# A change to a kernel

A Trainium2 kernel in Tile for eight cores. Each change is traced through the code before it is run; then its result is given, and at the end why.

## The inputs

From the reference program:

~~~python
kernel_name = 'mk_decoder_preln_d1_seqx_r8_921ffb'
~~~

The reference program's inputs, by name, type and shape, before any split over the cores:

~~~text
x: bfloat16 [16, 256, 128]
ctx_1024: bfloat16 [16, 1601, 128]
L0_attn_Wq: bfloat16 [128, 128]
L0_attn_bq: bfloat16 [128]
L0_attn_Wk: bfloat16 [128, 128]
L0_attn_bk: bfloat16 [128]
L0_attn_Wv: bfloat16 [128, 128]
L0_attn_bv: bfloat16 [128]
L0_attn_Wo: bfloat16 [128, 128]
L0_attn_bo: bfloat16 [128]
L0_xattn_prefix_k: bfloat16 [10, 128]
L0_xattn_prefix_v: bfloat16 [10, 128]
L0_ffn_wg: bfloat16 [64, 128]
L0_ffn_shared_w1: bfloat16 [768, 128]
L0_ffn_shared_w2: bfloat16 [128, 384]
L0_ffn_expert_w1: bfloat16 [64, 768, 128]
L0_ffn_expert_w2: bfloat16 [64, 128, 384]
~~~

## The kernel

This version passes the check below.

~~~python
from contextlib import ExitStack
import numpy as np
import ml_dtypes
from concourse import mybir
import concourse.bass as bass
from concourse.kernels.custom_comms.mesh import (
    tile_mesh_allgather_device,
    tile_mesh_alltoall_device,
)
BF = mybir.dt.bfloat16
F16 = mybir.dt.float16
F32 = mybir.dt.float32
I16 = mybir.dt.int16
I32 = mybir.dt.int32
ALU = mybir.AluOpType
ACT = mybir.ActivationFunctionType
AX = mybir.AxisListType
RG = [list(range(8))]
SHARD = ("core_a", "core_b", "hbm")
CAP = 160
def input_shard_spec():
    return {
        "x": (SHARD, None, None),
        "ctx_1024": (SHARD, None, None),
        "L0_ffn_expert_w1": (SHARD, None, None),
        "L0_ffn_expert_w2": (SHARD, None, None),
    }
def _consts():
    P = np.arange(128)
    ident = np.eye(128)
    upper = (P[:, None] <= P[None, :]).astype(np.float32)
    e, t = P // 32, P % 32
    same = e[:, None] == e[None, :]
    strict = (same & (t[:, None] < t[None, :])).astype(np.float32)
    incl = (same & (t[:, None] <= t[None, :])).astype(np.float32)
    causal = np.where(P[None, :] <= P[:, None], 0.0, -1e30)
    ones = np.ones((128, 128))
    tile128 = (t * 128.0 + 256.0)[:, None]
    cb = np.concatenate([ident, causal, ones, upper, strict, incl, tile128, tile128], 1)
    inv = 1.0 / 10000.0 ** (np.arange(0, 128, 2, dtype=np.float32) / 128)
    fr = np.repeat(np.arange(256, dtype=np.float32)[:, None] * inv[None], 2, -1)
    cos, sin = np.cos(fr).T, np.sin(fr).T
    sin = sin * np.where(P % 2 == 0, -1.0, 1.0)[:, None]
    ch = np.concatenate([cos, sin], 1)
    s = np.tile(P[:, None], (1, 5)).astype(np.float32)
    s[:, 4] = 128 + P % 32
    cf = np.concatenate([s, (e * 160.0)[:, None], (e[:, None] == np.arange(4)[None, :]) * 1.0], 1)
    return cb.astype(ml_dtypes.bfloat16), ch.astype(np.float16), cf.astype(np.float32)
def kernel(tc, ins, outs):
    E = mybir.EngineType
    with tc.manual_schedule(engines={E.DVE, E.PE, E.Activation}):
        _kernel(tc, ins, outs)
def _kernel(tc, ins, outs):
    E = mybir.EngineType
    nc = tc.nc
    out = outs[0]
    g = lambda n: ins["L0_" + n]
    x, ctx = ins["x"], ins["ctx_1024"]
    cb_np, ch_np, cf_np = _consts()
    cb_d = nc.inline_tensor(cb_np, name="cb_const")
    ch_d = nc.inline_tensor(ch_np, name="ch_const")
    cf_d = nc.inline_tensor(cf_np, name="cf_const")
    xall = nc.dram_tensor("xall", [4352, 192], F16)
    nc.scalar.preload_act_table_set("natural_log_exp_and_others")
    pid = nc.vector.partition_id()
    es = ExitStack()
    per = es.enter_context(tc.sbuf_pool(name="per", bufs=1))
    pre_cm = tc.sbuf_pool(name="pre", bufs=1)
    pre = pre_cm.__enter__()
    sp, aq, pq = nc.sync.dma_start, nc.scalar.dma_start, nc.gpsimd.dma_start
    V, S, T = nc.vector, nc.scalar, nc.tensor
    eps = per.tile([128, 1], F32, name="eps")
    scr = per.tile([128, 1], F32, name="scr")
    ident16 = per.tile([128, 128], F16, name="ident16")
    xb = per.tile([128, 2, 2, 128], BF, name="xb")
    ch = per.tile([128, 512], F16, name="ch")
    cb = per.tile([128, cb_np.shape[1]], BF, name="cb")
    cf = per.tile([128, cf_np.shape[1]], F32, name="cf")
    wq = per.tile([128, 4, 128], BF, name="wqkvo")
    wsw = per.tile([128, 2, 128], BF, name="wsw")
    bc = per.tile([128, 8], BF, name="bc")
    bcf = per.tile([128, 4], F32, name="bcf")
    bor = per.tile([1, 128], BF, name="bor")
    zrow = per.tile([1, 192], F16, name="zrow")
    va = [pre.tile([128, 13, 129], BF, name=f"va{b}") for b in range(2)]
    kl = [pre.tile([128, 128], BF, name=f"kl{b}") for b in range(2)]
    wgn = pre.tile([64, 128], BF, name="wgn")
    w1n = per.tile([128, 9, 2, 3, 128], BF, name="w1n")
    w2n = per.tile([128, 9, 384], BF, name="w2n")
    V.memset(eps[:], 1e-5)
    for b in range(2):
        V.memset(va[b][:, :, 128:129], 1.0)
    nc.gpsimd.memset(ident16[:], 0.0)
    nc.gpsimd.affine_select(
        out=ident16[:], in_=ident16[:], compare_op=ALU.not_equal, fill=1.0, base=0, pattern=[[-1, 128]], channel_multiplier=1)
    sp(out=xb[:, 0], in_=x[0, :, :].rearrange("(t p) c -> p t c", p=128))
    aq(out=wq[:, 0, :], in_=g("attn_Wq")[:, :])
    aq(out=wq[:, 1, :], in_=g("attn_Wk")[:, :])
    sp(out=xb[:, 1], in_=x[1, :, :].rearrange("(t p) c -> p t c", p=128))
    col = lambda n: g(n)[:].rearrange("(p o) -> p o", o=1)
    for i, n in enumerate(["attn_bq", "attn_bk"]):
        pq(out=bc[:, i : i + 1], in_=col(n))
        src = g(n)[:].rearrange("(p two) -> two p", two=2)
        dst = bc[:, 2 + i : 3 + i].rearrange("(p two) o -> two p o", two=2)
        for j in range(2):
            pq(out=dst[j], in_=src[1 - j].rearrange("(p o) -> p o", o=1))
    sp(out=ch[:], in_=ch_d[:, :])
    aq(out=wq[:, 2, :], in_=g("attn_Wv")[:, :])
    sp(out=cb[:], in_=cb_d[:, :])
    aq(out=wq[:, 3, :], in_=g("attn_Wo")[:, :])
    pq(out=bc[:, 4:5], in_=col("attn_bv"))
    pq(out=bor[:], in_=g("attn_bo")[:].rearrange("(o p) -> o p", o=1))
    for b in range(2):
        sp(out=va[b][0:65, 12, 0:128], in_=ctx[b, 1536:1601, :])
        sp(out=kl[b][0:65, :], in_=ctx[b, 1536:1601, :])
    for b in range(2):
        sp(out=va[b][:, 0:12, 0:128], in_=ctx[b, 0:1536, :].rearrange("(p j) c -> p j c", j=12))
        pq(out=kl[b][65:75, :], in_=g("xattn_prefix_k")[:, :])
        pq(out=va[b][65:75, 12, 0:128], in_=g("xattn_prefix_v")[:, :])
    sp(out=wgn[:], in_=g("ffn_wg")[:, :])
    sp(out=cf[:], in_=cf_d[:, :])
    sp(out=w1n[:, 8], in_=g("ffn_shared_w1")[:, :].rearrange("(a p f) h -> p a f h", a=2, p=128))
    sp(out=w2n[:, 8], in_=g("ffn_shared_w2")[:, :])
    for e in (0, 2, 4, 6, 1, 3, 5, 7):
        sp(out=w1n[:, e], in_=g("ffn_expert_w1")[e, :, :].rearrange("(a p f) h -> p a f h", a=2, p=128))
        if e == 0:
            sp(out=w2n[:, 0:8], in_=g("ffn_expert_w2")[:, :, :].rearrange("e h f -> h e f"))
    cosT, sinT = ch[:, 0:256], ch[:, 256:512]
    ident, causal, ones, upper, strict, incl = (cb[:, i * 128 : i * 128 + 128] for i in range(6))
    tile128 = cb[:, 768:770]
    s_k = lambda k: cf[:, k : k + 1]
    off160 = cf[:, 5:6]
    sel4 = cf[:, 6:10]
    M = per.tile([128, 2, 129], BF, name="M")
    iota_t = per.tile([128, 4096], I16, name="iota_t")
    iota_j = per.tile([128, 640], I16, name="iota_j")
    nc.gpsimd.memset(zrow[:], 0.0)
    pq(out=xall[128:129, :], in_=zrow[:])
    ps1_cm = tc.psum_pool(name="ps1", bufs=1)
    ps = ps1_cm.__enter__()
    NB = dict(S=3, B=2, C=1, T=2)
    def bk(tag, shape, dt=F32, name="bk"):
        return ps.tile(shape, dt, name=name, tag=tag, bufs=NB[tag])
    class Norm:
        def __init__(self, src, dst, name):
            n = len(src)
            self.src, self.dst, self.n = src, dst, n
            self.st = per.tile([128, n, 6], F32, name=name + "st")
            self.mv = per.tile([128, n, 2], F32, name=name + "mv")
            self.rs = per.tile([128, 2, n], F32, name=name + "rs")
        def stats(self, t):
            V.bn_stats(self.st[:, t, :], self.src[t])
            V.bn_aggr(self.mv[:, t, :], self.st[:, t, :])
        def rstd(self):
            S.activation(self.rs[:, 0, :], self.mv[:, :, 1], ACT.Ln, bias=eps[:])
            S.activation(self.rs[:, 1, :], self.rs[:, 0, :], ACT.Exp, scale=-0.5)
        def apply(self, t):
            V.tensor_scalar(
                out=self.dst[t], in0=self.src[t], scalar1=self.mv[:, t, 0:1], scalar2=self.rs[:, 1, t : t + 1],
                op0=ALU.subtract, op1=ALU.mult)
        def front(self):
            for t in range(self.n):
                V.bn_stats(self.st[:, t, :], self.src[t])
            for t in range(self.n):
                V.bn_aggr(self.mv[:, t, :], self.st[:, t, :])
            self.rstd()
        def back(self):
            for t in range(self.n):
                self.apply(t)
    kT = [pre.tile([128, 13 * 128], BF, name=f"kT{b}") for b in range(2)]
    wT = per.tile([128, 81 * 128], BF, name="wT")
    eidx = [8, 0, 2, 4, 6, 1, 3, 5, 7]
    w1T = lambda e, i: wT[:, (eidx.index(e) * 9 + i) * 128 : (eidx.index(e) * 9 + i + 1) * 128]
    w2T = lambda e, f: w1T(e, 6 + f)
    blocks = []
    for b in range(2):
        for j in range(13):
            if j < 12:
                blocks.append((kT[b], j * 128, va[b][:, j, 0:128], 128))
            else:
                blocks.append((kT[b], j * 128, kl[b][0:75, :], 75))
    for n, e in enumerate(eidx):
        for i in range(9):
            src = w1n[:, e, i // 3, i % 3, :] if i < 6 else w2n[:, e, :].rearrange("h (p f) -> h f p", f=3)[:, i - 6, :]
            blocks.append((wT, (n * 9 + i) * 128, src, 128))
    units = []
    for bl in blocks:
        if units and units[-1][0][0] is bl[0] and len(units[-1]) < 8:
            units[-1].append(bl)
        else:
            units.append([bl])
    pend = []
    def flush(eng):
        if pend:
            dst, o, w, tp = pend.pop()
            if eng is S:
                S.copy(dst[:, o : o + w], tp[:, 0:w])
            else:
                V.tensor_copy(dst[:, o : o + w], tp[:, 0:w])
    def fill(engs, alloc=None):
        for c in engs:
            flush(S if c == "S" else V)
            if units:
                u = units.pop(0)
                tp = alloc("U", [128, 1024], BF, "tp") if alloc else bk("T", [128, 1024], BF, "tp")
                w = 0
                for dst, o, src, kk in u:
                    T.transpose(tp[:, w : w + kk], src, ident[0:kk, 0:kk])
                    w += kk
                pend.append((u[0][0], u[0][1], w, tp))
    B2 = range(2)
    h1 = pre.tile([128, 4, 128], F16, name="h1")
    l1 = [Norm([xb[:, b, t, :] for t in B2], [h1[:, 2 * b + t, :] for t in B2], f"l1{b}") for b in B2]
    for b in B2:
        l1[b].front()
    d, s = (v.rearrange("p i (c two) -> p i c two", two=2) for v in (wsw[:], wq[:, 0:2, :]))
    S.copy(d[:, :, :, 0], s[:, :, :, 1])
    S.copy(d[:, :, :, 1], s[:, :, :, 0])
    for b in B2:
        l1[b].back()
    V.tensor_copy(bcf[:], bc[:, 0:4])
    hT = pre.tile([128, 512], F16, name="hT")
    for b in B2:
        hp = bk("CB"[b], [128, 256], F16, "hp")
        for t in B2:
            T.transpose(hp[:, t * 128 : (t + 1) * 128], h1[:, 2 * b + t, :], ident16[:])
        S.copy(hT[:, b * 256 : b * 256 + 256], hp[:])
    scale = 1.0 / float(np.sqrt(np.float32(128.0)))
    ra = [pre.tile([128, 2, 256], F16, name=f"ra{b}") for b in B2]
    rb = [pre.tile([128, 2, 256], F16, name=f"rb{b}") for b in B2]
    v = pre.tile([128, 4, 128], F16, name="v")
    pqu, pqs = {}, {}
    def rope_pe(b):
        o = slice(b * 256, b * 256 + 256)
        pqu[b], pqs[b] = bk("S", [128, 2, 256], F32, "pqu"), bk("SB"[b], [128, 2, 256], F32, "pqs")
        for dst, w in ((pqs[b], wsw), (pqu[b], wq)):
            for i in B2:
                T.matmul(dst[:, i, :], w[:, i, :], hT[:, o], start=True, stop=True)
        for i in B2:
            S.activation(ra[b][:, i, :], pqu[b][:, i, :], ACT.Identity, bias=bcf[:, i : i + 1])
    def rope_sin(b, i):
        V.scalar_tensor_tensor(
            out=rb[b][:, i, :], in0=pqs[b][:, i, :], scalar=bcf[:, 2 + i : 3 + i], in1=sinT, op0=ALU.add, op1=ALU.mult)
    def rope_cos(b):
        V.tensor_tensor(out=ra[b][:], in0=ra[b][:], in1=cosT.unsqueeze(1).to_broadcast([128, 2, 256]), op=ALU.mult)
    def rope_add(b):
        V.tensor_tensor(out=ra[b][:], in0=ra[b][:], in1=rb[b][:], op=ALU.add)
    def value():
        pv = bk("T", [128, 4, 128], F32, "pv")
        for t in range(4):
            T.matmul(pv[:, t, :], hT[:, t * 128 : (t + 1) * 128], wq[:, 2, :], start=True, stop=True)
        S.copy(v[:], pv[:])
    rope_pe(0)
    rope_pe(1)
    value()
    nc.gpsimd.tensor_copy(M[:, :, 128], tile128)
    nc.gpsimd.iota(iota_j[:, 0:512], pattern=[[160, 4], [1, 128]], base=0, channel_multiplier=0)
    nc.gpsimd.iota(iota_j[:, 512:640], pattern=[[160, 4], [1, 32]], base=128, channel_multiplier=0)
    for c in range(8):
        nc.gpsimd.iota(iota_t[:, c * 512 : c * 512 + 512], pattern=[[1, 512]], base=256 + c * 512, channel_multiplier=0)
    crow = pre.tile([128, 128], F32, name="crow")
    xc = pre.tile([128, 4, 128], F32, name="xc")
    def const_row():
        cps = bk("C", [128, 128], F32, "cps")
        T.matmul(cps[:], bc[:, 4:5].to_broadcast([128, 128]), wq[:, 3, :], start=True, stop=False)
        T.matmul(cps[:], ones[0:1, :], bor[:], start=False, stop=True)
        S.copy(crow[:], cps[:])
        for t in range(4):
            nc.gpsimd.tensor_tensor(out=xc[:, t, :], in0=xb[:, t // 2, t % 2, :], in1=crow[:], op=ALU.add)
    sums = per.tile([128, 2, 4], F32, name="sums")
    nm = per.tile([128, 2, 4], F32, name="nm")
    pr = [pre.tile([128, 384], F16, name=f"pr{b}") for b in B2]
    pT = [pre.tile([128, 384], F16, name=f"pT{b}") for b in B2]
    oT = [pre.tile([128, 256], F16, name=f"oT{b}") for b in B2]
    x1 = [per.tile([128, 2, 128], F32, name=f"x1_{b}") for b in B2]
    sc = {}
    hq = [pre.tile([128, 2, 128], F16, name=f"hq{b}") for b in B2]
    l2 = [Norm([x1[b][:, t, :] for t in B2], [hq[b][:, t, :] for t in B2], f"l2{b}") for b in B2]
    qT = [pre.tile([128, 256], F16, name=f"qT{b}") for b in B2]
    sls = (slice(0, 128), slice(128, 384))
    def scores(b):
        q, k = ra[b][:, 0, :], ra[b][:, 1, :]
        sc[b] = bk("B", [128, 384], F32, f"sc{b}")
        T.matmul(sc[b][:, 0:128], q[:, 0:128], k[:, 0:128], start=True, stop=False)
        T.matmul(sc[b][:, 0:128], ident, causal, start=False, stop=True)
        T.matmul(sc[b][:, 128:384], q[:, 128:256], k[:], start=True, stop=False)
        T.matmul(sc[b][:, 256:384], ident, causal, start=False, stop=True)
    def soft(b):
        for t, sl in enumerate(sls):
            V.tensor_reduce(out=nm[:, 0, 2 * b + t : 2 * b + t + 1], in_=sc[b][:, sl], axis=AX.X, op=ALU.max)
        V.tensor_scalar(
            out=nm[:, 1, 2 * b : 2 * b + 2], in0=nm[:, 0, 2 * b : 2 * b + 2], scalar1=-scale, scalar2=None, op0=ALU.mult)
        for t, sl in enumerate(sls):
            i = 2 * b + t
            S.activation(
                pr[b][:, sl], sc[b][:, sl], ACT.Exp, bias=nm[:, 1, i : i + 1], scale=scale, accum_out=sums[:, 0, i : i + 1])
    def ptrans(b):
        ptp = bk("S", [128, 384], F16, "ptp")
        for j in range(3):
            T.transpose(ptp[:, j * 128 : (j + 1) * 128], pr[b][:, j * 128 : (j + 1) * 128], ident16[:])
        V.tensor_copy(pT[b][:], ptp[:])
    def pvmul(b):
        op = bk("S", [128, 256], F32, "op")
        T.matmul(op[:], v[:, 2 * b, :], pT[b][:, 0:256], start=True, stop=False)
        T.matmul(op[:, 128:256], v[:, 2 * b + 1, :], pT[b][:, 256:384], start=False, stop=True)
        S.copy(oT[b][:], op[:])
        V.reciprocal(sums[:, 1, 2 * b : 2 * b + 2], sums[:, 0, 2 * b : 2 * b + 2])
    def oproj(b):
        pw = bk("S", [128, 2, 128], F32, "pw")
        for t in B2:
            T.matmul(pw[:, t, :], oT[b][:, t * 128 : (t + 1) * 128], wq[:, 3, :], start=True, stop=True)
        for t in B2:
            V.scalar_tensor_tensor(
                out=x1[b][:, t, :], in0=pw[:, t, :], scalar=sums[:, 1, 2 * b + t : 2 * b + t + 1], in1=xc[:, 2 * b + t, :],
                op0=ALU.mult, op1=ALU.add)
        l2[b].front()
    def query(b):
        l2[b].back()
        hp = bk("CB"[b], [128, 256], F16, "hp2")
        for t in B2:
            T.transpose(hp[:, t * 128 : (t + 1) * 128], hq[b][:, t, :], ident16[:])
        S.copy(qT[b][:], hp[:])
    rope_sin(0, 0)
    rope_sin(0, 1)
    rope_cos(0)
    rope_add(0)
    scores(0)
    fill("S")
    rope_sin(1, 0)
    rope_sin(1, 1)
    soft(0)
    rope_cos(1)
    rope_add(1)
    fill("S")
    scores(1)
    const_row()
    ptrans(0)
    soft(1)
    pvmul(0)
    ptrans(1)
    fill("S")
    oproj(0)
    pvmul(1)
    fill("S")
    query(0)
    oproj(1)
    fill("S")
    x2 = [per.tile([128, 2, 128], F32, name=f"x2_{b}") for b in B2]
    x2h = [per.tile([128, 2, 128], F16, name=f"x2h_{b}") for b in B2]
    dg = pre.tile([128, 4, 128], BF, name="dg")
    mx = per.tile([128, 4, 5], F32, name="mx")
    rd = per.tile([128, 4], F32, name="rd")
    xp = [pre.tile([128, 13, 128], F16, name=f"xp{u}") for u in range(4)]
    qu = lambda u: qT[u // 2][:, (u % 2) * 128 : (u % 2 + 1) * 128]
    po = {}
    sqt = {}
    def sq_pe(u, c):
        n = min(512, 1611 - c * 512)
        sqt[u, c] = bk("S", [128, 512], F32, "sq")
        T.matmul(sqt[u, c][:, 0:n], qu(u), kT[u // 2][:, c * 512 : c * 512 + n], start=True, stop=True)
    def sq_max(u, c):
        V.reduce_max(mx[:, u, c : c + 1], sqt[u, c][:, 0 : min(512, 1611 - c * 512)], axis=AX.X)
    def sq_end(u):
        V.tensor_reduce(out=mx[:, u, 4:5], in_=mx[:, u, 0:4], axis=AX.X, op=ALU.max, negate=True)
        V.tensor_scalar(out=dg[:, u, :], in0=ident, scalar1=mx[:, u, 4:5], scalar2=None, op0=ALU.mult)
    def sq(u, c):
        sq_pe(u, c)
        sq_max(u, c)
        if c == 3:
            sq_end(u)
    def sT(u, gi):
        j0 = gi * 4
        n = min(4, 13 - j0)
        kk = 128 if gi < 3 else 75
        s_ = bk("B", [128, 4, 128], F32, "sT")
        for j in range(j0, j0 + n):
            T.matmul(s_[0:kk, j - j0, :], kT[u // 2][:, j * 128 : j * 128 + kk], qu(u), start=True, stop=False)
            T.matmul(s_[0:kk, j - j0, :], ones[:, 0:kk], dg[:, u, :], start=False, stop=True)
        S.activation(xp[u][0:kk, j0 : j0 + n, :], s_[0:kk, 0:n, :], ACT.Exp)
    def pvx(u, gi):
        if gi == 0:
            po[u] = bk("C", [128, 129], F32, "po")
        j0 = gi * 4
        for j in range(j0, min(j0 + 4, 13)):
            kk = 128 if j < 12 else 75
            T.matmul(po[u][:], xp[u][0:kk, j, :], va[u // 2][0:kk, j, :], start=(j == 0), stop=(j == 12))
    def x2u(u):
        b, t = u // 2, u % 2
        V.reciprocal(rd[:, u : u + 1], po[u][:, 128:129])
        V.scalar_tensor_tensor(
            out=x2[b][:, t, :], in0=po[u][:, 0:128], scalar=rd[:, u : u + 1], in1=x1[b][:, t, :], op0=ALU.mult, op1=ALU.add)
    xs = per.tile([128, 4, 192], F16, name="xs")
    hT3 = per.tile([128, 512], F16, name="hT3")
    mk = per.tile([128, 4, 64], BF, name="mk")
    wgT = per.tile([128, 64], BF, name="wgT")
    x2T = per.tile([128, 512], F16, name="x2T")
    m8 = per.tile([128, 4, 8], F32, name="m8")
    nmx = per.tile([128, 4], F32, name="nmx")
    rep = per.tile([128, 4, 64], F32, name="rep")
    ex = per.tile([128, 4, 64], F32, name="ex")
    e8 = per.tile([128, 4, 8], F32, name="e8")
    den = per.tile([128, 2, 4], F32, name="den")
    l3 = [Norm([x2[b][:, t, :] for t in B2], [xs[:, 2 * b + t, 0:128] for t in B2], f"l3{b}") for b in B2]
    lp = {}
    def gate_pe(b):
        hp = bk("S", [128, 256], F16, "hp3")
        for t in B2:
            T.transpose(hp[:, t * 128 : (t + 1) * 128], xs[:, 2 * b + t, 0:128], ident16[:])
        S.copy(hT3[:, b * 256 : b * 256 + 256], hp[:])
    def gate_lp(b):
        lp[b] = bk("S", [128, 2, 64], F32, "lp")
        for t in B2:
            o = b * 256 + t * 128
            T.matmul(lp[b][:, t, :], hT3[:, o : o + 128], wgT[:], start=True, stop=True)
    def top8(b):
        r = slice(2 * b, 2 * b + 2)
        for t in B2:
            V.max(m8[:, 2 * b + t, :], lp[b][:, t, :])
        for t in B2:
            V.match_replace(rep[:, 2 * b + t, :], m8[:, 2 * b + t, :], lp[b][:, t, :], -3.0e38)
        V.tensor_tensor(out=mk[:, r, :], in0=rep[:, r, :], in1=lp[b][:], op=ALU.is_lt)
        V.tensor_scalar(out=nmx[:, r], in0=m8[:, r, 0], scalar1=-1.0, scalar2=None, op0=ALU.mult)
    def gexp(b):
        for t in B2:
            i = 2 * b + t
            S.activation(e8[:, i, :], m8[:, i, :], ACT.Exp, bias=nmx[:, i : i + 1], accum_out=den[:, 0, i : i + 1])
            S.activation(ex[:, i, :], lp[b][:, t, :], ACT.Exp, bias=nmx[:, i : i + 1])
    def gw(b):
        r = slice(2 * b, 2 * b + 2)
        V.tensor_scalar(out=den[:, 0, r], in0=den[:, 0, r], scalar1=1.1920929e-07, scalar2=None, op0=ALU.max)
        V.reciprocal(den[:, 1, r], den[:, 0, r])
        V.tensor_tensor(out=ex[:, r, :], in0=ex[:, r, :], in1=mk[:, r, :], op=ALU.mult)
        V.tensor_tensor(
            out=xs[:, r, 128:192], in0=ex[:, r, :], in1=den[:, 1, r].unsqueeze(2).to_broadcast([128, 2, 64]), op=ALU.mult)
    xv = xall[256:4352, :].rearrange("(r b t p) c -> b r t p c", r=8, b=2, t=2)
    def publish(b):
        tile_mesh_allgather_device(
            tc, xv[b], xs[:, 2 * b : 2 * b + 2, :], "R p t c -> S R t p c", replica_groups=RG, stream=f"h{b}")
    for c in range(4):
        sq_pe(0, c)
        sq_max(0, c)
        if c == 1:
            query(1)
    sq_end(0)
    for c in range(4):
        sq(1, c)
    fill("S")
    for gi in range(4):
        sT(0, gi)
        sq(2, gi)
    fill("S")
    for gi in range(4):
        sT(1, gi)
        if gi < 2:
            pvx(0, 2 * gi)
            pvx(0, 2 * gi + 1)
        if gi == 1:
            x2u(0)
        sq(3, gi)
    fill("S")
    tpg = bk("T", [128, 64], BF, "tpg")
    T.transpose(tpg[:], wgn[:], ident[0:64, 0:64])
    for gi in range(4):
        sT(2, gi)
        if gi < 2:
            pvx(1, 2 * gi)
            pvx(1, 2 * gi + 1)
        if gi == 1:
            x2u(1)
            l3[0].stats(0)
            l3[0].stats(1)
    sT(3, 0)
    sT(3, 1)
    for gi in range(4):
        pvx(2, gi)
    S.copy(wgT[:], tpg[:])
    l3[0].rstd()
    sT(3, 2)
    l3[0].back()
    sT(3, 3)
    x2u(2)
    l3[1].stats(0)
    gate_pe(0)
    for gi in range(4):
        pvx(3, gi)
    gate_lp(0)
    fill("S")
    x2u(3)
    l3[1].stats(1)
    l3[1].rstd()
    fill("S")
    top8(0)
    l3[1].back()
    gexp(0)
    gate_pe(1)
    fill("S")
    gw(0)
    publish(0)
    gate_lp(1)
    top8(1)
    snd = per.tile([128, 2, 128], BF, name="snd")
    cp = bk("S", [128, 2, 128], F32, "cp")
    for gg in B2:
        lm = mk[:].rearrange("p t (e g) -> p (t e) g", g=2)[:, :, gg]
        T.matmul(cp[:, gg, :], lm, upper, start=True, stop=True)
    V.tensor_copy(snd[:], cp[:])
    with tc.collective(replica_groups=RG, shared_outs=[M[:]], sems=1, stream="m") as cc:
        (recv,) = cc.sems
        inc = 0
        for gg in B2:
            inc += cc.remote_dma_broadcast_einops(
                M[:, gg, 0:128], snd[:, gg, :], remote_sem=recv, rearrange="R (t S e) f -> S (e R t) f", sizes=dict(t=4, e=4))
        cc.wait_inc(recv, inc, acquire=[M[:]])
    gexp(1)
    gw(1)
    publish(1)
    nc.scalar.activation(scr[:], eps[:], ACT.Silu)
    for b in B2:
        nc.gpsimd.tensor_copy(x2h[b][:], x2[b][:])
    fill("SVSS")
    while units or pend:
        fill("S")
    for b in B2:
        xt = bk("C", [128, 256], F16, "xt")
        for t in B2:
            T.transpose(xt[:, t * 128 : (t + 1) * 128], x2h[b][:, t, :], ident16[:])
        S.copy(x2T[:, b * 256 : b * 256 + 256], xt[:])
    ps1_cm.__exit__(None, None, None)
    pre_cm.__exit__(None, None, None)
    ps2 = es.enter_context(tc.psum_pool(name="ps2", bufs=1, reuse_waits="tile"))
    moe = es.enter_context(tc.sbuf_pool(name="moe", bufs=1, reuse_waits="tile"))
    NB2 = dict(Q=4, U=2, X=1, Y=1)
    def b2(tag, shape, dt=F32, name="b2"):
        return ps2.tile(shape, dt, name=name, tag=tag, bufs=NB2[tag])
    gs = moe.tile([128, 3, 512], BF, name="gs")
    rng = moe.tile([128, 2, 2], F32, name="rng")
    H = [moe.tile([128, 2, 640], BF, name=f"H{gg}") for gg in B2]
    idf = moe.tile([128, 10], F32, name="idf")
    idi = moe.tile([128, 10], I32, name="idi")
    wsl = moe.tile([128, 10], F32, name="wsl")
    ST = moe.tile([128, 12, 2, 1024], BF, name="ST")
    xg = moe.tile([128, 10, 192], F16, name="xg")
    XT = [moe.tile([128, 4, 160], F16, name=f"XT{gg}") for gg in B2]
    GT = [moe.tile([128, 3, 4, 160], BF, name=f"GT{gg}") for gg in B2]
    Yw = moe.tile([128, 10, 128], BF, name="Yw")
    sup = {}
    def shared_up(f):
        a, c = b2("U", [128, 512], name="sa"), b2("U", [128, 512], name="sc2")
        T.matmul(c[:], w1T(8, 3 + f), hT3[:], start=True, stop=True)
        T.matmul(a[:], w1T(8, f), hT3[:], start=True, stop=True)
        sl = moe.tile([128, 512], BF, name="sl", bufs=2)
        S.activation(sl[:], c[:], ACT.Silu)
        sup[f] = a, sl
    def shared_mul(f):
        V.tensor_tensor(out=gs[:, f, :], in0=sup[f][0][:], in1=sup[f][1][:], op=ALU.mult)
    bp = b2("Y", [128, 2, 2], name="bp")
    T.matmul(bp[:, 0, :], strict, M[:, :, 127], start=True, stop=True)
    T.matmul(bp[:, 1, :], incl, M[:, :, 127], start=True, stop=True)
    V.tensor_scalar(out=rng[:], in0=bp[:], scalar1=float(CAP), scalar2=off160, op0=ALU.min, op1=ALU.add)
    G = {}
    def masks(gg):
        V.tensor_scalar(out=H[gg][:, 0, :], in0=iota_j[:], scalar1=rng[:, 0, gg : gg + 1], scalar2=None, op0=ALU.is_ge)
        V.tensor_scalar(
            out=H[gg][:, 1, :], in0=iota_j[:], scalar1=rng[:, 1, gg : gg + 1], scalar2=-1.0, op0=ALU.is_ge, op1=ALU.mult)
        V.tensor_scalar(
            out=M[:, gg, 0:128], in0=M[:, gg, 0:128], scalar1=bp[:, 0, gg : gg + 1], scalar2=255.0, op0=ALU.add, op1=ALU.min)
    def gmul(n):
        gg, k = done[n]
        G[n] = b2("Q", [128, 129], name="G")
        for h in B2:
            T.matmul(G[n][:], H[gg][:, h, k * 128 : (k + 1) * 128], M[:, gg, :], start=(h == 0), stop=(h == 1))
    def slots(n):
        gg, k = done[n]
        kk = gg * 5 + k
        jk = moe.tile([128, 128], BF, name="jk", bufs=2)
        V.tensor_scalar(
            out=jk[:], in0=G[n][:, 0:128], scalar1=s_k(k), scalar2=G[n][:, 128:129], op0=ALU.is_le, op1=ALU.add,
            accum_out=idf[:, kk : kk + 1])
        V.tensor_copy(idi[:, kk : kk + 1], idf[:, kk : kk + 1])
        nc.gpsimd.indirect_dma_start(
            xg[:, kk, :], None, xall[:, :], bass.IndirectOffsetOnAxis(ap=idi[:, kk : kk + 1], axis=0))
    stv = iota_t[:].rearrange("p (h c i f) -> p h i c f", h=2, c=4, i=2)
    stx = lambda kk, hi: kk if not hi else 10 + kk // 5
    def onehot(kk, i, hi=0, at=None):
        V.tensor_scalar(
            out=ST[:, stx(kk, hi) if at is None else at, i, :].rearrange("p (c f) -> p c f", c=4), in0=stv[:, hi, i],
            scalar1=idf[:, kk : kk + 1], scalar2=None, op0=ALU.is_equal)
    def weight(n):
        gg, k = done[n]
        kk = gg * 5 + k
        if k < 4:
            V.tensor_copy(wsl[:, kk : kk + 1], xg[:, kk, bass.ds(pid * 8 + (128 + 2 * k + gg), 1)])
        else:
            jw = moe.tile([128, 4], F32, name="jw", bufs=2)
            wv = moe.tile([128, 8], F32, name="wv", bufs=2)
            V.tensor_copy(wv[:], xg[:, kk, bass.ds(pid * 8 + 128, 8)])
            V.scalar_tensor_tensor(
                out=jw[:], in0=wv[:].rearrange("p (k g) -> p k g", g=2)[:, :, gg], scalar=1.0, in1=sel4, op0=ALU.mult, op1=ALU.mult,
                accum_out=wsl[:, kk : kk + 1])
    def xpose(n):
        gg, k = done[n]
        kk = gg * 5 + k
        xq = b2("X", [128, 128], F16, "xq")
        T.transpose(xq[:], xg[:, kk, 0:128], ident16[:])
        if k < 4:
            S.copy(XT[gg][:, k, 0:128], xq[:])
        else:
            S.copy(XT[gg][:, :, 128:160], xq[:].rearrange("p (e s) -> p e s", e=4))
    def up(n):
        gg, k = done[n]
        e = k * 2 + gg
        c, a = b2("U", [128, 3, 160], name="ec"), b2("U", [128, 3, 160], name="ea")
        for f in range(3):
            T.matmul(c[:, f, :], w1T(e, 3 + f), XT[gg][:, k, :], start=True, stop=True)
        for f in range(3):
            T.matmul(a[:, f, :], w1T(e, f), XT[gg][:, k, :], start=True, stop=True)
        sl = moe.tile([128, 3, 160], BF, name="sle", bufs=2)
        S.activation(sl[:], c[:], ACT.Silu)
        V.tensor_tensor(out=GT[gg][:, :, k, :], in0=a[:], in1=sl[:], op=ALU.mult)
    def down(n):
        gg, k = done[n]
        kk = gg * 5 + k
        y = b2("Y", [128, 128], name="y")
        if k < 4:
            for f in range(3):
                T.matmul(y[:], GT[gg][:, f, k, 0:128], w2T(k * 2 + gg, f), start=(f == 0), stop=(f == 2))
        else:
            for kq in range(4):
                for f in range(3):
                    T.matmul(
                        y[32 * kq : 32 * kq + 32, :], GT[gg][:, f, kq, 128:160], w2T(kq * 2 + gg, f),
                        start=(f == 0), stop=(f == 2), tile_position=(0, 32 * kq))
        S.activation(Yw[:, kk, :], y[:], ACT.Copy, scale=wsl[:, kk : kk + 1])
    done = [(0, 4), (0, 0), (0, 1), (0, 2), (0, 3), (1, 4), (1, 0), (1, 1), (1, 2), (1, 3)]
    KK = [gg * 5 + k for gg, k in done]
    accs = {}
    def comb(i, hi, n, start, stop, tag="Q", at=None):
        for h in B2:
            qi = (i, hi, h)
            if start:
                accs[qi] = b2(tag[h % len(tag)], [128, 512], name="acc")
            T.matmul(
                accs[qi][:], Yw[:, KK[n], :], ST[:, stx(KK[n], hi) if at is None else at, i, h * 512 : h * 512 + 512],
                start=start, stop=stop)
    so = [moe.tile([128, 8, 256], BF, name=f"so{i}") for i in B2]
    def evac(i, hi, h, eng):
        dst = so[i][:, 4 * hi + 2 * h : 4 * hi + 2 * h + 2, :].rearrange("p c f -> p (c f)")
        if eng is S:
            S.copy(dst, accs[i, hi, h][:])
        else:
            V.tensor_copy(dst, accs[i, hi, h][:])
    masks(0)
    for n in range(4):
        gmul(n)
    slots(0)
    gmul(4)
    slots(1)
    shared_up(0)
    slots(2)
    masks(1)
    gmul(5)
    gmul(6)
    slots(3)
    gmul(7)
    slots(4)
    shared_mul(0)
    gmul(8)
    slots(5)
    gmul(9)
    shared_up(1)
    slots(6)
    shared_mul(1)
    slots(7)
    slots(8)
    shared_up(2)
    slots(9)
    shared_mul(2)
    fl = moe.tile([128, 2, 4], BF, name="fl")
    fi = moe.tile([1, 9], I32, name="fi")
    V.tensor_scalar(
        out=fl[:], in0=idf[:].rearrange("p (g k) -> p g k", k=5)[:, :, 0:4], scalar1=2303.5, scalar2=None, op0=ALU.is_gt)
    def flags():
        fp_ = b2("Y", [1, 8], name="flp")
        T.matmul(fp_[:], ones[:, 0:1], fl[:].rearrange("p g k -> p (g k)"), start=True, stop=True)
        V.tensor_copy(fi[:, 0:8], fp_[:])
        with nc.allow_low_precision("counts up to 1024"):
            V.tensor_reduce(out=fi[:, 8:9], in_=fp_[:], axis=AX.X, op=ALU.add)
        return nc.values_load(
            fi[0:1, 8:9], engines=[E.PE, E.DVE], min_val=0, max_val=1024, skip_runtime_bounds_check_because="a count")
    order = [1, 2, 3, 4, 0, 6, 7, 8, 9, 5]
    ready, low = [], [[], []]
    def step_down(n):
        weight(n)
        down(n)
        ready.append(n)
    def step_comb(i, n):
        comb(i, 0, n, not low[i], len(low[i]) == 9)
        low[i].append(n)
    xpose(0)
    xpose(1)
    onehot(KK[1], 0)
    up(1)
    xpose(2)
    flag = flags()
    onehot(KK[2], 0)
    up(2)
    xpose(3)
    step_down(1)
    for n in (3, 4, 6, 7, 8, 9):
        onehot(KK[n], 0)
        up(n)
        if n == 4:
            xpose(5)
        if n < 9:
            xpose(6 if n == 4 else n + 1)
        old = list(ready)
        ready.clear()
        for m in old:
            step_comb(0, m)
        if n == 6:
            step_down(4)
            onehot(KK[0], 0)
            step_down(0)
        else:
            step_down(n - 1)
    onehot(KK[5], 0)
    onehot(KK[0], 0, 1)
    onehot(KK[5], 0, 1)
    for m in ready:
        step_comb(0, m)
    ready.clear()
    step_down(9)
    step_down(5)
    comb(0, 1, 0, True, False, "U")
    for n in range(2):
        onehot(KK[order[n]], 1)
        step_comb(1, order[n])
    step_comb(0, 9)
    step_comb(0, 5)
    comb(0, 1, 5, False, True, "U")
    def rare(i):
        with tc.If(flag > 0):
            for n in range(1, 10):
                if n != 5:
                    onehot(KK[n], i, 1, KK[n])
                    comb(i, 1, n, False, True, at=KK[n])
    def finish(i):
        rare(i)
        for hi in B2:
            evac(i, hi, 0, S)
            evac(i, hi, 1, V)
        ri = moe.tile([128, 8, 256], BF, name=f"ri{i}")
        tile_mesh_alltoall_device(tc, ri[:], so[i][:], replica_groups=RG, stream=f"a{i}")
        return ri
    def total(i, ri):
        fo = moe.tile([128, 2, 128], BF, name=f"fo{i}")
        fp = [b2("U", [128, 128], name="fp") for t in B2]
        for t in B2:
            tok = bass.ds(i * 256 + t, 128, step=2)
            for f in range(3):
                T.matmul(fp[t][:], gs[:, f, tok], w2T(8, f), start=(f == 0), stop=False)
            T.matmul(fp[t][:], x2T[:, tok], ident16[:], start=False, stop=False)
        for t in B2:
            for r in range(8):
                T.matmul(fp[t][:], ri[:, r, bass.ds(t, 128, step=2)], ident, start=False, stop=(r == 7))
        S.copy(fo[:, 0, :], fp[0][:])
        V.tensor_copy(fo[:, 1, :], fp[1][:])
        og = moe.tile([128, 8, 256], BF, name=f"og{i}")
        tile_mesh_allgather_device(
            tc, og[:], fo[:].rearrange("p t c -> p (t c)"), "R p f -> S p R f", replica_groups=RG, stream=f"o{i}")
        nc.sync.dma_start(out=out[:, :, :].rearrange("(r b) (p t) c -> b p r (t c)", b=2, t=2)[i], in_=og[:])
    ri0 = finish(0)
    for n in (0, 5):
        onehot(KK[n], 1, 1)
    for n in order[2:]:
        onehot(KK[n], 1)
        step_comb(1, n)
    for m in (0, 5):
        comb(1, 1, m, m == 0, m == 5, "XY")
    ri1 = finish(1)
    total(0, ri0)
    total(1, ri1)
    es.close()
~~~

## The check

Each version is built for the chip and then run in the instruction-level simulator with its race detector on. The run must end, and the outputs must be finite and agree with the reference within bounds. A version can fail by a data race, a semaphore race, a deadlock, NaN or inf, wrong values, a read of memory that it has not written, or a refusal by the build. The simulator fills memory that was never written with NaN and refuses most reads of bytes that still belong to an earlier tile. Tile gives a tile its slot at its first write; tiles of one tag take their slots in the order in which the code first writes them, while other ready work may be reordered; a deadlock over slots is found when the kernel is built. The race detector takes semaphore waits and drains, with what follows from them, as order. Queue order serves between TensorE's matmuls and transposes, except in the row-tile case below; on another engine it does not order a compute instruction's write after an earlier compute instruction's read, whatever the distance. It also counts as data races, when nothing orders them, two engines on one PSUM bank and 32-partition quadrant, reads included; two matmuls from different row tiles of one tiling mode into one bank and quadrant; and two Pool instructions in which different Q7 cores both read or both write the same 16 partitions, the cores being counted from each operand's start partition. A wait on an engine's compute instruction covers its earlier compute instructions. Most reads of SBUF or PSUM bytes last written under another tensor's name are refused, padding included.

## Change 1, to the kernel above

~~~diff
--- before.py
+++ after.py
@@ -202,7 +202,7 @@
             flush(S if c == "S" else V)
             if units:
                 u = units.pop(0)
-                tp = alloc("U", [128, 1024], BF, "tp") if alloc else bk("T", [128, 1024], BF, "tp")
+                tp = alloc("XY"[len(units) % 2], [128, 1024], BF, "tp") if alloc else bk("T", [128, 1024], BF, "tp")
                 w = 0
                 for dst, o, src, kk in u:
                     T.transpose(tp[:, w : w + kk], src, ident[0:kk, 0:kk])
@@ -469,34 +469,36 @@
             x2u(1)
             l3[0].stats(0)
             l3[0].stats(1)
+    l3[0].rstd()
     sT(3, 0)
+    S.copy(wgT[:], tpg[:])
+    l3[0].back()
     sT(3, 1)
-    for gi in range(4):
+    for gi in range(2):
         pvx(2, gi)
-    S.copy(wgT[:], tpg[:])
-    l3[0].rstd()
+    gate_pe(0)
     sT(3, 2)
-    l3[0].back()
+    for gi in range(2, 4):
+        pvx(2, gi)
     sT(3, 3)
+    gate_lp(0)
     x2u(2)
     l3[1].stats(0)
-    gate_pe(0)
+    top8(0)
     for gi in range(4):
         pvx(3, gi)
-    gate_lp(0)
+    gexp(0)
     fill("S")
     x2u(3)
     l3[1].stats(1)
     l3[1].rstd()
-    fill("S")
-    top8(0)
-    l3[1].back()
-    gexp(0)
-    gate_pe(1)
-    fill("S")
     gw(0)
     publish(0)
+    l3[1].back()
+    fill("S")
+    gate_pe(1)
     gate_lp(1)
+    fill("S")
     top8(1)
     snd = per.tile([128, 2, 128], BF, name="snd")
     cp = bk("S", [128, 2, 128], F32, "cp")
@@ -517,14 +519,7 @@
     nc.scalar.activation(scr[:], eps[:], ACT.Silu)
     for b in B2:
         nc.gpsimd.tensor_copy(x2h[b][:], x2[b][:])
-    fill("SVSS")
-    while units or pend:
-        fill("S")
-    for b in B2:
-        xt = bk("C", [128, 256], F16, "xt")
-        for t in B2:
-            T.transpose(xt[:, t * 128 : (t + 1) * 128], x2h[b][:, t, :], ident16[:])
-        S.copy(x2T[:, b * 256 : b * 256 + 256], xt[:])
+    fill("SS")
     ps1_cm.__exit__(None, None, None)
     pre_cm.__exit__(None, None, None)
     ps2 = es.enter_context(tc.psum_pool(name="ps2", bufs=1, reuse_waits="tile"))
@@ -656,6 +651,7 @@
     gmul(4)
     slots(1)
     shared_up(0)
+    fill("S", b2)
     slots(2)
     masks(1)
     gmul(5)
@@ -667,14 +663,23 @@
     gmul(8)
     slots(5)
     gmul(9)
+    fill("S", b2)
     shared_up(1)
+    fill("S", b2)
     slots(6)
     shared_mul(1)
     slots(7)
     slots(8)
     shared_up(2)
+    while units or pend:
+        fill("S", b2)
     slots(9)
     shared_mul(2)
+    for b in B2:
+        xt = b2("XY"[b], [128, 256], F16, "xt")
+        for t in B2:
+            T.transpose(xt[:, t * 128 : (t + 1) * 128], x2h[b][:, t, :], ident16[:])
+        S.copy(x2T[:, b * 256 : b * 256 + 256], xt[:])
     fl = moe.tile([128, 2, 4], BF, name="fl")
     fi = moe.tile([1, 9], I32, name="fi")
     V.tensor_scalar(
@@ -696,19 +701,22 @@
     def step_comb(i, n):
         comb(i, 0, n, not low[i], len(low[i]) == 9)
         low[i].append(n)
+    def hot(n):
+        for i in B2:
+            onehot(KK[n], i)
     xpose(0)
     xpose(1)
-    onehot(KK[1], 0)
+    hot(1)
     up(1)
     xpose(2)
     flag = flags()
-    onehot(KK[2], 0)
     up(2)
+    hot(2)
     xpose(3)
     step_down(1)
     for n in (3, 4, 6, 7, 8, 9):
-        onehot(KK[n], 0)
         up(n)
+        hot(n)
         if n == 4:
             xpose(5)
         if n < 9:
@@ -717,24 +725,25 @@
         ready.clear()
         for m in old:
             step_comb(0, m)
+            step_comb(1, m)
         if n == 6:
             step_down(4)
-            onehot(KK[0], 0)
+            hot(0)
             step_down(0)
         else:
             step_down(n - 1)
-    onehot(KK[5], 0)
-    onehot(KK[0], 0, 1)
-    onehot(KK[5], 0, 1)
-    for m in ready:
+    hot(5)
+    for i in B2:
+        for n in (0, 5):
+            onehot(KK[n], i, 1)
+    old = list(ready)
+    for m in old:
         step_comb(0, m)
-    ready.clear()
     step_down(9)
     step_down(5)
+    for m in old:
+        step_comb(1, m)
     comb(0, 1, 0, True, False, "U")
-    for n in range(2):
-        onehot(KK[order[n]], 1)
-        step_comb(1, order[n])
     step_comb(0, 9)
     step_comb(0, 5)
     comb(0, 1, 5, False, True, "U")
@@ -770,11 +779,8 @@
             tc, og[:], fo[:].rearrange("p t c -> p (t c)"), "R p f -> S p R f", replica_groups=RG, stream=f"o{i}")
         nc.sync.dma_start(out=out[:, :, :].rearrange("(r b) (p t) c -> b p r (t c)", b=2, t=2)[i], in_=og[:])
     ri0 = finish(0)
-    for n in (0, 5):
-        onehot(KK[n], 1, 1)
-    for n in order[2:]:
-        onehot(KK[n], 1)
-        step_comb(1, n)
+    step_comb(1, 9)
+    step_comb(1, 5)
     for m in (0, 5):
         comb(1, 1, m, m == 0, m == 5, "XY")
     ri1 = finish(1)
~~~

### Trace

**Step 1. Hunks in order.**
- `fill`: with `alloc`, the tile takes tag `"XY"[len(units) % 2]` instead of `"U"`.
- Gate section: `l3[0]` work, `gate_pe(0)`, `gate_lp(0)`, `top8(0)` and `gexp(0)` move earlier. The section as a whole touches ps1 tags S, B, C and T.
- Tail of ps1: `fill("SVSS")` and its drain become `fill("SS")`; the `xt` transposes leave ps1.
- MoE front: `fill("S", b2)` three times, then a drain; `xt` on tags X and Y of ps2.
- `hot(n)` writes both `ST[:, kk, i]`; `step_comb(1, m)` joins the loop and uses tag Q.
- After `finish(0)`, only `step_comb(1, 9)` and `(1, 5)` remain.

**Step 2. Gate order: values.** `l3[0].stats` runs inside `sT(2, 1)`. Then come `rstd`, `back`, `gate_pe(0)` and `gate_lp(0)`. `wgT` is copied from `tpg` before `gate_lp(0)`. `top8(0)` reads `lp[0]`, and `gexp(0)` reads the `m8` and `nmx` from `top8(0)`. `gw(0)` follows and precedes `publish(0)`. For attention, `pvx(2, 2)` and `(2, 3)` need `xp[2]`, finished by `sT(2, 3)`. `x2u(2)` follows the last `pvx(2, ·)`, and `pvx(3, ·)` follows `sT(3, 3)`. Every value has an earlier writer.

**Step 3. Gate order: slots.** C has one slot. `po[2]` needs `x2u(1)`, and `po[3]` needs `x2u(2)`, which sits before `top8(0)` on VectorE; neither waits on later PE work. S has three slots, taken by `hp3(0)`, `lp0`, `hp3(1)`, `lp1`, `cp`. `hp3(1)` uses a slot left by `sq`, `lp1` follows the release of `hp3(0)`, and `cp` follows `gexp(0)`. All these releases are issued earlier. `tpg` is released by `S.copy(wgT[:], tpg[:])`, before the next fill. No cycle.

**Step 4. Counting fills.** kT gives 13 blocks per batch, cut 8+5, so 4 units. wT gives 81 blocks, so 11 units. Total 15. Fills before the tail: five through `oproj(1)`, three through `sq(3, ·)`, three in the gate section, so 11. `fill("SS")` makes 13. Each call flushes the previous unit first, so after call 13 `pend` holds the thirteenth unit, in a T tile of ps1, and two units remain. Their sources `w1n` and `w2n`, and target `wT`, are in `per`, so closing `pre` does not touch them.

**Step 5. Is the pending tile read after its pool closes?** Yes. `ps1_cm.__exit__` runs, and the first `fill("S", b2)` after `shared_up(0)` then issues `S.copy(dst[:, o : o + w], tp[:, 0:w])`. In between, PE writes `bp` on Y, five G tiles on the four Q slots, and `c` then `a` on U. That touches seven of eight banks. A tile's release depends on all its accessors, this copy included, and ps2 has `reuse_waits="tile"`. The new tile in that bank must therefore wait for the copy. If the bank belongs to Y, Q or the `c` slot, PE stops before `c`, the Silu waits on `c`, and the copy behind it on ScalarE never issues: a hang. If it belongs to `a`, the Silu needs only `c`, so the copy runs and `a` follows. If it belongs to X, nothing waits.

**Step 6. Which bank is it?** T tiles in write order: `pv` is 0, fills 1–8, `tpg` is 9, fills 9–13 are 10–14. The pending tile is number 14, slot 0 if two slots alternate. Tags of ps1 by first use are C, B, S, T, so T would be banks 6 and 7. Tags of ps2 by first use are Y, Q, U, X: bank 0, banks 1–4, banks 5–6, bank 7. Bank 6 is then the second U slot, that of `a`. Counting by the dictionaries instead, T is again 6 and 7, and bank 6 is X. Both layouts escape the hang, but the printed lines do not show the placement, nor whether the builder accepts an access after exit. The risk stays open.

**Step 7. First ps2 fill, tag Y.** After the pop `len(units)` is 1, so the tag is Y, whose single slot holds `bp`. `masks(1)`, written later, still reads `bp[:, 0, gg : gg + 1]`. Does PE waiting there block VectorE? VectorE runs `slots(0..2)`, which need G[0] to G[2] from PE work already issued, then `masks(1)`, which needs only `bp`, `rng`, `M` and `iota_j`. `bp` is released and the transposes proceed. That is a stall and no more.

**Step 8. The other fills and `xt`.** The second fill flushes Y, pops the last unit and takes X. The third flushes it; the drain loop finds nothing. The tile is 1024 BF elements, 2 KiB, one bank. `xt` takes X then Y, released by ScalarE copies before `flp` and `xq`. `x2h` and `x2T` are in `per`, and `total` reads `x2T` much later. Every `wT` block is copied before `up(1)`.

**Step 9. Combine loop.** `ready` is [1] on entry. At n=3, m is 1; at n=4, 2; at n=6, 3, then 4 and 0 are appended; at n=7, 4 and 0; at n=8, 6; at n=9, 7. `old` is [8] at the end, as a copy, so the appended 9 and 5 do not enter it. Each `low[i]` receives 1,2,3,4,0,6,7,8,9,5: ten entries, start on the first and stop on the tenth. For i=1 the last two come after `finish(0)`. `hot` covers 1,2,3,4,6,7,8,9,0,5, each before its comb.

**Step 10. Slots and overwrites in the combine.** The Q slots of the G tiles are free after `slots(9)`; two accumulators per i fill all four. U is free after `up(9)` for `comb(0, 1, 0, …, "U")`. X and Y serve i=1 once `xq` and the last `y` have been read. In `rare(0)`, `at=KK[n]` overwrites only `ST[:, KK[n], 0]`, whose low combs are complete; the i=1 plane used by `step_comb(1, 9)` is untouched. High one-hots for 0 and 5 go to rows 10 and 11 for both i, before use.

**Step 11. Weighing.** The reordered arithmetic has its writers ahead of its readers, and the tag Y wait resolves through `masks(1)`. The riskiest access is the copy of T tile 14 after `ps1` exits. Under a release that waits for every accessor it is closed by `S.activation(sl[:], c[:], ACT.Silu)`, which does not need `a`, in the likely placements. Otherwise it would most probably hang at build. The forecast leans narrowly to a pass.

Verdict before the run: it passes the check (chance of passing: 57 in 100).

### Result

The version deadlocked.

~~~text
concourse.bass_interp.DeadlockException: Deadlock detected!
Core 0, ins I-863, BassTilePoolBoundary (release boundary of pool ps1) from kernel.py::523 deadlocked waiting for instruction I-927, InstTensorCopy from kernel.py::197 to complete in instruction I-863
Core 0, ins I-863, BassTilePoolBoundary (release boundary of pool ps1) from kernel.py::523 deadlocked waiting for instruction I-1639, BassTileRelease from test.py::544 to start in instruction I-863
Core 0, ins I-865, BassTilePoolBoundary (alloc boundary of pool ps2) from kernel.py::525 deadlocked waiting for instruction I-863, BassTilePoolBoundary (release boundary of pool ps1) from kernel.py::523 to start in instruction I-865
Core 0, ins I-886, InstMatmult from kernel.py::552 deadlocked waiting for instruction I-865, BassTilePoolBoundary (alloc boundary of pool ps2) from kernel.py::525 to complete in instruction I-886
Core 0, ins I-887, InstMatmult from kernel.py::553 deadlocked waiting for instruction I-865, BassTilePoolBoundary (alloc boundary of pool ps2) from kernel.py::525 to complete in instruction I-887
Core 0, ins I-887, InstMatmult from kernel.py::553 deadlocked waiting for instruction I-886, InstMatmult from kernel.py::552 to start in instruction I-887
Core 0, ins I-888, InstTensorScalarPtr from kernel.py::554 deadlocked waiting for instruction I-886, InstMatmult from kernel.py::552 to complete in instruction I-888
Core 0, ins I-888, InstTensorScalarPtr from kernel.py::554 deadlocked waiting for instruction I-887, InstMatmult from kernel.py::553 to complete in instruction I-888
Core 0, ins I-888, InstTensorScalarPtr from kernel.py::554 deadlocked waiting for instruction I-865, BassTilePoolBoundary (alloc bou
~~~

## Trying a fix

I-863, the release boundary of `ps1` (line 523), waits for I-927, the `S.copy` of `flush` at line 197, and for tile release I-1639. I-865, the `ps2` boundary (525), waits for I-863; the `bp` matmuls I-886 and I-887 (552, 553) wait for I-865. The message is cut in I-888. The change's `fill("SS")` ends 13 of 15 fills with unit 13 pending in a `ps1` T tile. Its copy then comes on ScalarE behind the Silu of `shared_up(0)`, whose matmul is behind `bp` on TensorE: a cycle. Step 5 had the late copy but tied it to one bank; the boundary holds all of `ps2`. A repair must issue that copy before `ps1` exits. One `flush(S)` does so and leaves both remaining units to the `ps2` fills.

~~~diff
--- before.py
+++ after.py
@@ -521,4 +521,5 @@
         nc.gpsimd.tensor_copy(x2h[b][:], x2[b][:])
     fill("SS")
+    flush(S)
     ps1_cm.__exit__(None, None, None)
     pre_cm.__exit__(None, None, None)
~~~

With `pend` empty, `ps1` closes on instructions issued before its exit. Unit 14 then takes Y and unit 15 takes X, and later flushes touch only `ps2` tiles. The remaining risk is the Y wait: TensorE needs the release of `bp`, whose last reader `masks(1)` is written later, but VectorE reaches it with G tiles already issued. No space is added. A pass is likely, though a fault after `ps1` may still be hidden. Chance of passing: 80 in 100.

The patched version passed the check.

The pass bears out the cycle and shows that the Y wait behind `bp` resolves; nothing ran on a chip. The patch cures the fault and gives up only the deferral of unit 13's copy past the exit. "A repair must issue that copy before `ps1` exits" is too strong: by the written order, a place after the exit but ahead of ScalarE work that needs `ps2` would also break the ring, untested. The ring's stretch from the `bp` matmuls through the matmul into `c` and the Silu to the copy comes from the code, as no printed line of the message shows it.

## Why change 1 failed

The deciding rule comes from the message: the new pool's boundary waits for the old pool's boundary, which waits for an access to an old tile even when that access is written after the exit. `tc.manual_schedule(engines={E.DVE, E.PE, E.Activation})` likely keeps ScalarE and TensorE in written order, which closes the ring.

Before the change, `while units or pend:` followed by `fill("S")` emptied `pend` ahead of the exit.

On a chip. The build stops while the instructions are being ordered, so no program exists and nothing reaches a chip.

The trace in hindsight. Step 5 found the late copy and the right ring, through the Silu and ScalarE order. It then assumed that `reuse_waits="tile"` made only the new tile in the same bank wait, so that a lucky bank would escape. Step 6 rested on that and guessed banks. On its first layout `bp` was in bank 0 and the pending tile in bank 6, yet `bp` was held.

Step 11 then called the risk closed "in the likely placements" and forecast a pass.

The printed code gave a warning that needed no bank: `ps1_cm.__exit__` stands before an access to a `ps1` tile, and that access stands behind work that needs the successor pool. The unit counts of step 4 recount correctly. The patched version keeps the Y tile of step 7, and its pass agrees with that step's finding of a stall and no hang.

To carry over. When a change defers a flush past a pool's exit, list every tile of that pool still to be accessed, and check whether that access is issued behind work in the pool that reuses the space. Do not rely on a guessed bank layout to clear it, even under `reuse_waits="tile"`.
